# Moving eight tiles of the row gather from the Pool queue's indirect DMAs to row-by-row DMAs on the SP queue

A Trainium2 kernel in raw Bass, reviewed for correctness before it was run.

## The reference

~~~python
import numpy as np
import jax
import jax.numpy as jnp
def _softmax(x, axis=-1):
    return jax.nn.softmax(x, axis=axis)
def _gelu(x):
    return jax.nn.gelu(x, approximate=True)
def _silu(x):
    return jax.nn.silu(x)
def _sigmoid(x):
    return jax.nn.sigmoid(x)
def _layernorm(x, axis=-1, eps=1e-05):
    m = jnp.mean(x, axis=axis, keepdims=True)
    v = jnp.var(x, axis=axis, keepdims=True)
    return (x - m) / jnp.sqrt(v + eps)
def _scatter_add(tgt, idx, src, axis=0):
    return tgt.at[idx].add(src)
def _segment_sum(src, seg, n):
    return jax.ops.segment_sum(src, seg, n)
kernel_name = 'mk_gnn_resnorm_d1_gnn_r32_e8a216'
def setup_inputs(seed: int=0):
    np.random.seed(seed)
    _w = jnp.asarray
    def _rec_inputs():
        import jax
        import jax.numpy as jnp
        _gk = jax.random.key(seed)
        x = -0.0005121 + 1.001 * jax.random.normal(jax.random.fold_in(_gk, 1), (3125, 64), jnp.float32)
        _s = jax.random.randint(jax.random.fold_in(_gk, 2), (25000,), 0, 3125, jnp.int32)
        _d = jax.random.randint(jax.random.fold_in(_gk, 3), (25000,), 0, 3125, jnp.int32)
        _loop = jnp.arange(3125, dtype=jnp.int32)
        src = jnp.concatenate([_s, _d, _loop])
        dst = jnp.concatenate([_d, _s, _loop])
        _o = jnp.argsort(dst, stable=True)
        src = src[_o]
        dst = dst[_o]
        edge_weight1 = jax.random.uniform(jax.random.fold_in(_gk, 12), (53125, 1), jnp.float32, 0.0, 0.999999)
        return (x, src, dst, edge_weight1)
    x, src, dst, edge_weight1 = _rec_inputs()
    def _L0_gnn_setup():
        import jax, jax.numpy as jnp
        import numpy as np
        N_NODES = 50000
        N_EDGES = 25000
        NODE_NF = 64
        HIDDEN_NF = 128
        def _linear_params(key, fan_in, fan_out):
            kw, kb = jax.random.split(key)
            bound = 1.0 / np.sqrt(fan_in)
            W = jax.random.uniform(kw, (fan_in, fan_out), minval=-bound, maxval=bound, dtype=jnp.float32)
            b = jax.random.uniform(kb, (fan_out,), minval=-bound, maxval=bound, dtype=jnp.float32)
            return (W, b)
        key = jax.random.key(seed)
        ks = jax.random.split(key, 8)
        h = jax.random.normal(ks[0], (N_NODES, NODE_NF), dtype=jnp.float32)
        row = jax.random.randint(ks[1], (N_EDGES,), 0, N_NODES)
        col = jax.random.randint(ks[2], (N_EDGES,), 0, N_NODES)
        dist = jax.random.uniform(ks[3], (N_EDGES, 1), dtype=jnp.float32)
        eW1, eb1 = _linear_params(ks[4], 2 * NODE_NF + 1, HIDDEN_NF)
        eW2, eb2 = _linear_params(ks[5], HIDDEN_NF, HIDDEN_NF)
        nW1, nb1 = _linear_params(ks[6], HIDDEN_NF + NODE_NF, HIDDEN_NF)
        nW2, nb2 = _linear_params(ks[7], HIDDEN_NF, NODE_NF)
        return {'h': h, 'row': row, 'col': col, 'dist': dist, 'eW1': eW1, 'eb1': eb1, 'eW2': eW2, 'eb2': eb2, 'nW1': nW1, 'nb1': nb1, 'nW2': nW2, 'nb2': nb2}
    _L0_gnn_all = _L0_gnn_setup()
    _L0_gnn_in = {k: v for k, v in _L0_gnn_all.items() if k in ('eW1', 'eb1', 'eW2', 'eb2', 'nW1', 'nb1', 'nW2', 'nb2')}
    del _L0_gnn_all
    return {'x': x, 'src': src, 'dst': dst, 'edge_weight1': edge_weight1, 'L0_gnn_eW1': _L0_gnn_in['eW1'], 'L0_gnn_eb1': _L0_gnn_in['eb1'], 'L0_gnn_eW2': _L0_gnn_in['eW2'], 'L0_gnn_eb2': _L0_gnn_in['eb2'], 'L0_gnn_nW1': _L0_gnn_in['nW1'], 'L0_gnn_nb1': _L0_gnn_in['nb1'], 'L0_gnn_nW2': _L0_gnn_in['nW2'], 'L0_gnn_nb2': _L0_gnn_in['nb2']}
def reference(x, src, dst, edge_weight1, L0_gnn_eW1, L0_gnn_eb1, L0_gnn_eW2, L0_gnn_eb2, L0_gnn_nW1, L0_gnn_nb1, L0_gnn_nW2, L0_gnn_nb2):
    import jax
    import jax.numpy as jnp
    def _L0_gnn_ref(h, row, col, dist, eW1, eb1, eW2, eb2, nW1, nb1, nW2, nb2):
        import jax, jax.numpy as jnp
        import numpy as np
        N_NODES = 50000
        N_EDGES = 25000
        NODE_NF = 64
        HIDDEN_NF = 128
        def _linear_params(key, fan_in, fan_out):
            kw, kb = jax.random.split(key)
            bound = 1.0 / np.sqrt(fan_in)
            W = jax.random.uniform(kw, (fan_in, fan_out), minval=-bound, maxval=bound, dtype=jnp.float32)
            b = jax.random.uniform(kb, (fan_out,), minval=-bound, maxval=bound, dtype=jnp.float32)
            return (W, b)
        edge_in = jnp.concatenate([h[row], h[col], dist], axis=1)
        e = jax.nn.silu(edge_in @ eW1 + eb1)
        e = jax.nn.silu(e @ eW2 + eb2)
        agg = jax.ops.segment_sum(e, row, num_segments=h.shape[0])
        node_in = jnp.concatenate([h, agg], axis=1)
        out = jax.nn.silu(node_in @ nW1 + nb1) @ nW2 + nb2
        return out
    x = _layernorm(x + _L0_gnn_ref(x, src, dst, edge_weight1, L0_gnn_eW1, L0_gnn_eb1, L0_gnn_eW2, L0_gnn_eb2, L0_gnn_nW1, L0_gnn_nb1, L0_gnn_nW2, L0_gnn_nb2), axis=-1)
    return x
_drawn_inputs = setup_inputs
def setup_inputs(seed=0):
    import zlib
    import numpy as np
    out = dict(_drawn_inputs(seed))
    spreads = {}
    factors = {'edge_weight1': 39.441, 'L0_gnn_nb1': 4.257}
    for name, (base, spread) in spreads.items():
        noise = np.random.default_rng([zlib.crc32(name.encode()), seed]).standard_normal(out[name].shape)
        drawn = base * np.exp(spread * noise) if base else spread * noise
        out[name] = jnp.asarray(drawn.astype(out[name].dtype))
    for name, factor in factors.items():
        out[name] = (out[name] * factor).astype(out[name].dtype)
    return out
~~~

## The kernel before

This version passed the check below.

Parts that the change does not touch are left out, as marked.

~~~python
from contextlib import ExitStack
import concourse.bass as bass
from concourse import mybir
F32 = mybir.dt.float32
BF16 = mybir.dt.bfloat16
I32 = mybir.dt.int32
ALU = mybir.AluOpType
ACT = mybir.ActivationFunctionType
AX = mybir.AxisListType
ENG = mybir.EngineType
NODES, NF, HID = 3125, 64, 128
EDGES = 53125
LO = 125
WIN = NODES // LO
EP = 125
ECOL = EDGES // EP
SLOT = 128
GT = 4
SPLITS = 3
EPS = 1e-5
ROUND = 1.5 * 2.0 ** 23
LOAD = [50, 30, 40, 46, 52, 52, 52, 52, 51]
CHUNKS = len(LOAD)
COL0 = [sum(LOAD[:k]) for k in range(CHUNKS)]
EVEN = [n + n % 2 for n in LOAD]
LEFT = WIN * (SLOT - 1)
# ... lines 27 to 29 left out
FULL = [full_tiles(k) for k in range(CHUNKS)]
COLS = [n + WIN for n in FULL]
SURE = [-(-(EP * sum(LOAD[:k + 1]) - LEFT) // SLOT) for k in range(CHUNKS)]
FLUSH = EDGES // SLOT
TILES = FLUSH + WIN
GROUPS = TILES // GT
TABLE = 512
CMAX, NMAX, BATCH = max(COLS), max(EVEN), 6
V = 4
HALF = WIN // 2 + 1
WSPLIT = [(0, HALF), (HALF, WIN)]
RING = 6
ENC = 8192
TAG = 1 << 29
assert sum(LOAD) == ECOL and TILES % GT == 0 and all(n % 2 == 0 for n in LOAD[:-1]) and V * CMAX <= 512
assert all(EP * COL0[k] // SLOT + FULL[k] <= TABLE for k in range(CHUNKS)) and EP * max(LOAD) + SLOT <= 8000
def chunk_of(g):
    for k in range(CHUNKS):
        if GT * (g + 1) <= SURE[k]:
# ... lines 49 to 52 left out
MATCH, SCAN, TOTAL, OFFSET, SUM, SLOTS, DEST, WINDOW, SORT, READ, CARRY, CLOSE, ENCODE, NODE_X, RESIDUAL = (
    "match", "scan", "total", "offset", "sum", "slots", "dest", "window", "sort", "read", "carry", "close", "encode",
    "node_x", "residual")
VECTOR, TENSOR = {}, {}
# ... lines 57 to 63 left out
def plan():
# ... lines 65 to 88 left out
    for k in range(4, CHUNKS):
# ... lines 90 to 99 left out
        at(VECTOR, a + 5, (SUM, k, 1))
        at(TENSOR, a + 6, (CARRY, k, 0))
        at(VECTOR, a + 6, (WINDOW, k, 0), (SLOTS, k, 0))
        steps = [21, 21, 22, 23, 23, 24, 25, 25, 26] if k == 4 else list(range(a + 6, a + 6 + len(batches(k))))
        sorts(k, *steps)
        last = steps[-1]
        at(TENSOR, last, (CLOSE, k, 0))
        at(VECTOR, last + 2, (READ, k, 0))
    for n in range(6):
        at(TENSOR, 84 + 2 * n, (NODE_X, n, 0))
    for i in range(4):
        at(VECTOR, 85 + 2 * i, (RESIDUAL, 0, i))
plan()
assert all((READ, k, 0) in sum((VECTOR.get(s, []) for s in range(SURE[k - 1] // GT - 1)), []) for k in range(1, CHUNKS))
CODED = {0: (0, COL0[1]), 1: (COL0[1], COL0[2]), 2: (COL0[2], COL0[3]), 3: (COL0[3], COL0[4]), 4: (COL0[4], ECOL)}
CODED_STEP = {3: 2, 8: 3, 10: 4}
CARRY_AT = {s: k for s, parts in TENSOR.items() for name, k, i in parts if name == CARRY}
BAT0 = [sum(len(batches(j)) for j in range(k)) for k in range(CHUNKS)]
FLUSH_GROUP = FLUSH // GT
SPANS = [(max(0, GT * n - FLUSH % GT), GT * n + GT - FLUSH % GT) for n in range(TILES // GT - FLUSH_GROUP)]
assert SPANS[-1][1] == WIN
PAIRS = [(b, min(b + 2, WIN)) for b in range(0, WIN, 2)]
PAIR_SPANS = [(a, min(a + 4, len(PAIRS))) for a in range(0, len(PAIRS), 4)]
PARTS = [(s, b, min(b + 4, WIN)) for s in range(1, SPLITS) for b in range(0, WIN, 4)]
USE_PQ = len(PAIR_SPANS)
USE_PARTS = USE_PQ + len(PAIRS)
USES = USE_PARTS + len(PARTS)
def part_use(s, b1):
    if s == 0:
        return USE_PQ + (b1 + 1) // 2 - 1
    return USE_PARTS + PARTS.index((s, (b1 - 1) // 4 * 4, b1))
OUT_SPANS = [(0, SPANS[1][1])] + SPANS[2:]
OUTS = len(OUT_SPANS)
LAST_SPLIT = [(0, 13), (13, 21), (21, WIN)]
ACT_SQUARES = (0, 1, 3)
ROWS = [(0, 112), (112, LO)]
def build(nc, x, src, dst, edge_weight, eW1, eb1, eW2, eb2, nW1, nb1, nW2, nb2, out):
    with ExitStack() as ctx:
        def sb(name, shape, dt=F32):
            return ctx.enter_context(nc.sbuf_tensor(name, shape, dt))
        def ps(name, shape, dt=F32):
            return ctx.enter_context(nc.psum_tensor(name, shape, dt))
        def sem(name):
            return ctx.enter_context(nc.semaphore(name))
        q_table = nc.dram_tensor("q_table", [NODES, HID], F32).ap()
        iota_i = sb("iota_i", [128, 512], I32)
        part_i = sb("part_i", [128, 1], I32)
        dest_i = sb("dest_i", [1, V, WIN], I32)
        iota_f = sb("iota_f", [128, 512])
        iota0_b = sb("iota0_b", [128, 128], BF16)
        iota1_b = sb("iota1_b", [128, 128], BF16)
        iota_w = sb("iota_w", [EP, WIN, 2], BF16)
        dest_c = sb("dest_c", [1, V, WIN])
        part_f = sb("part_f", [128, 1])
        four_p = sb("four_p", [128, 1])
        ident_f = sb("ident_f", [128, 128])
        ident_b = sb("ident_b", [128, 128], BF16)
        minus_b = sb("minus_b", [128, 128], BF16)
        pick_b = sb("pick_b", [SPLITS, SPLITS * SPLITS], BF16)
        before = sb("before", [128, 128])
        ones = sb("ones", [128, 128])
        ones3 = sb("ones3", [SPLITS, 128], BF16)
        w1_sb = sb("w1_sb", [2 * NF, 2, 2, HID])
# ... lines 163 to 172 left out
        x_sb = sb("x_sb", [LO, WIN * NF])
        xT = sb("xT", [2 * NF, len(PAIRS), LO])
        q_in_sb = sb("q_in_sb", [128, WIN * HID])
        q_sb = q_in_sb[0:LO, :].rearrange("p (b f) -> p b f", b=WIN)
# ... lines 177 to 186 left out
        enc_i = sb("enc_i", [EP, V - 1, ECOL], I32)
        enc_t = sb("enc_t", [EP, 2, ECOL], I32)
        load = sb("load", [EP, ECOL, V, 2], BF16)
        in_win = sb("in_win", [EP, WIN * NMAX], BF16)
        count = sb("count", [EP, WIN * NMAX], BF16)
        place = [sb(f"place{i}", [EP, WIN * (NMAX // 2)]) for i in range(2)]
        slot, tile, up, whole, delta = (sb(n, [EP, NMAX]) for n in ("slot", "tile", "up", "whole", "delta"))
        col2 = sb("col2", [EP, NMAX, 2], BF16)
        row2 = sb("row2", [EP, NMAX, 2], BF16)
# ... lines 196 to 201 left out
        upto_col = sb("upto_col", [WIN, 1])
        ge = sb("ge", [WIN, CMAX])
        queue_f = sb("queue_f", [1, CHUNKS + 1])
        queue_i = sb("queue_i", [1, CHUNKS + 1], I32)
        dest_hot = sb("dest_hot", [V * WIN, V, CMAX], BF16)
        rest = sb("rest", [128, V, WIN], BF16)
        restT = sb("restT", [V * WIN, 128], BF16)
        row_hot = sb("row_hot", [EP, 2, BATCH, SLOT], BF16)
        col_hot = sb("col_hot", [EP, 2, BATCH, CMAX], BF16)
        load_hot = sb("load_hot", [EP, 2, BATCH, V, CMAX], BF16)
        lo_i, low_i, w_i = (sb(n, [128, CMAX], I32) for n in ("lo_i", "low_i", "w_i"))
        w_rest = sb("w_rest", [128, 3, CMAX])
        lo2 = sb("lo2", [128, TABLE, 2], BF16)
        w_parts = sb("w_parts", [128, TABLE, SPLITS], BF16)
        q_index = sb("q_index", [128, TABLE], I32)
        p_at = sb("p_at", [1, TABLE], I32)
        agg_at = sb("agg_at", [1, TABLE], I32)
        q_rows = sb("q_rows", [128, RING, GT, HID])
        hot = sb("hot", [128, 3, GT, 128], BF16)
        hot32 = sb("hot32", [128, 4, GT, LO])
        hotT = sb("hotT", [128, 2, GT * 128], BF16)
        h1 = sb("h1", [128, 2, GT * 128])
        e2 = sb("e2", [128, 2, GT * 128])
        hT = sb("hT", [HID, 4, GT * LO])
        hT_first = sb("hT_first", [HID, LO])
        hid_sb = sb("hid_sb", [HID, 2, GT * LO])
        n2_sum = sb("n2_sum", [HID, 1])
        yc = x_sb[:].rearrange("p (b f) -> p b f", b=WIN)
        square = sb("square", [LO, NF])
        squared = sb("squared", [LO, GT, NF])
        stat = sb("stat", [LO, 4, WIN])
        eps_sb = sb("eps_sb", [LO, 1])
        sort_ps = [ps(f"sort_ps{i}", [128, V, 128]) for i in range(2)]
        turn_ps = ps("turn_ps", [128, 512])
        hotT_ps = turn_ps[:, 0:256].bitcast(BF16)
        restT_ps = turn_ps[0:V * WIN, 256:320].bitcast(BF16)
        flat_ps = [t[:].rearrange("p v c -> p (v c)") for t in sort_ps]
        earlier_ps = [t[0:EP, 0:WIN] for t in flat_ps]
        all_ps = [t[0:EP, 32:32 + WIN] for t in flat_ps]
        dest_ps = [t[0:V * WIN, 64:65] for t in flat_ps]
        upto_ps = [t[0:WIN, 66:67] for t in flat_ps]
        window_ps = [t[0:1, 128:256] for t in flat_ps]
        pre_ps = [ps(f"pre_ps{i}", [128, 512]) for i in range(2)]
        e_ps = [ps(f"e_ps{i}", [128, 512]) for i in range(2)]
        seg_ps = ps("seg_ps", [128, 512])
        y_banks = [e_ps[1], turn_ps, pre_ps[0], e_ps[0], turn_ps, pre_ps[0]]
        hid_banks = [flat_ps[0], flat_ps[1]] * 3 + [pre_ps[1]]
        work_ps = [pre_ps[0], pre_ps[1], e_ps[0], e_ps[1]]
        names = ("src_in src_rest_in dst_in w_landed x_in w1_in b2_in_sem w2_in nodes_in iotas_ready fills_ready zeros_ready "
                 "v_done ident_ready consts_ready agg_clear work_ready work_read wc_in "
                 "b2_ps_ready b2_copied q_stored enc_ready load_ready "
                 "totals_ready offsets_ready dest_ready dests_ready upto_ready window_ready window_read rest_ready restT_ready "
                 "to_ready hots_ready sort_mm sorted_ready index_ready sort_read w_split w_full w_parted "
                 "hot_ready w_placed hotT_ps_ready hotT_ready hot32_ready pre_ready h1_ready e_ready e2_ready seg_ready "
                 "agg_added agg_whole hx_ps_ready hx_ready x_centred hid_ps_ready hid_summed hid_ready y_ready y_read ln_var ln_squares ln_sd ln_done out_stored").split()
        (src_in, src_rest_in, dst_in, w_landed, x_in, w1_in, b2_in_sem, w2_in, nodes_in, iotas_ready, fills_ready, zeros_ready,
         v_done, ident_ready, consts_ready, agg_clear, work_ready, work_read, wc_in,
         b2_ps_ready, b2_copied, q_stored, enc_ready, load_ready,
         totals_ready, offsets_ready, dest_ready, dests_ready, upto_ready, window_ready, window_read, rest_ready, restT_ready,
         to_ready, hots_ready, sort_mm, sorted_ready, index_ready, sort_read, w_split, w_full, w_parted,
         hot_ready, w_placed, hotT_ps_ready, hotT_ready, hot32_ready, pre_ready, h1_ready, e_ready, e2_ready, seg_ready,
         agg_added, agg_whole, hx_ps_ready, hx_ready, x_centred, hid_ps_ready, hid_summed, hid_ready, y_ready, y_read, ln_var, ln_squares, ln_sd, ln_done, out_stored) = (
            sem(n) for n in names)
        rows_in = [sem(f"rows_in{i}") for i in range(RING)]
        HOTS = 1 + V
        FILLS = 7
        def table(t, t0, n, width):
            flat = t[:].rearrange("p t e -> p (t e)")
            at = slice(t0 * width, (t0 + n) * width) if isinstance(t0, int) else bass.ds(t0 * width, n * width)
            return flat[:, at].rearrange("p (t e) -> p t e", e=width)
        def windows_of(t, n):
            b0, b1 = SPANS[n]
            return t[:, 0:(b1 - b0) * LO].rearrange("p (b l) -> p b l", b=b1 - b0)
        block = ctx.enter_context(nc.Block())
        @block.sync
        def _(sp):
            def load_nodes(c0, c1, landed):
                for a, b in ROWS:
                    sp.dma_start(src_i[a:b, c0:c1], src.rearrange("(p t) -> p t", p=EP)[a:b, c0:c1]).then_inc(landed, 16)
            load_nodes(*CODED[0], src_in)
            for a, b in ROWS:
                sp.dma_start(w_in[a:b, :], edge_weight.rearrange("(p t) o -> p (t o)", p=EP)[a:b, :]).then_inc(w_landed, 16)
            for a, b in ROWS:
                sp.dma_start(dst_i[a:b, :], dst.rearrange("(p t) -> p t", p=EP)[a:b, :]).then_inc(dst_in, 16)
            load_nodes(COL0[1], ECOL, src_rest_in)
            sp.dma_start(eb1_sb[:], eb1.rearrange("(f a) -> f a", a=1)).then_inc(w2_in, 16)
            sp.dma_start(bw_in[:, 0, :], eb2.rearrange("(a f) -> a f", a=1)).then_inc(b2_in_sem, 16)
            sp.dma_start(bw_in[:, 1, :], eW1[2 * NF:2 * NF + 1, :]).then_inc(b2_in_sem, 16)
            sp.dma_start(w2_sb[:], eW2).then_inc(w2_in, 16)
            for e in range(2):
                sp.dma_start(n1x_sb[NF * e:NF * e + NF, e, :], nW1[0:NF, :]).then_inc(nodes_in, 16)
            sp.dma_start(n1a_sb[:], nW1[NF:NF + HID, :]).then_inc(nodes_in, 16)
            sp.dma_start(nb1_sb[:], nb1.rearrange("(f a) -> f a", a=1)).then_inc(nodes_in, 16)
            sp.dma_start(n2_sb[:], nW2).then_inc(nodes_in, 16)
            sp.dma_start(nb2_sb[:], nb2.rearrange("(a f) -> a f", a=1).to_broadcast([LO, NF])).then_inc(nodes_in, 16)
            q_rows_out = q_table.rearrange("(p b) f -> p b f", b=WIN)
            for n0, n1 in ((0, 7), (7, len(PAIRS))):
                sp.wait_ge(work_read, USE_PQ + n1)
                b0, b1 = PAIRS[n0][0], PAIRS[n1 - 1][1]
                for a, b in ROWS:
                    sp.dma_start(q_rows_out[a:b, b0:b1, :], q_sb[a:b, b0:b1, :]).then_inc(q_stored, 16)
            sp.wait_ge(b2_copied, SPLITS)
            sp.dma_start(p_table[LO:128].rearrange("p b s f -> p b (s f)"),
                         bw_part[:, 1].rearrange("p s f -> p (s f)").unsqueeze(1).to_broadcast([SPLITS, WIN, SPLITS * HID])) \
                .then_inc(wc_in, 16)
            for i, (b0, b1) in enumerate(LAST_SPLIT):
                sp.wait_ge(ln_done, i + 1)
                for a, b in ROWS:
                    sp.dma_start(out.rearrange("(p b) f -> p b f", b=WIN)[a:b, b0:b1, :],
                                 yc[a:b, b0:b1, :]).then_inc(out_stored, 16)
            sp.wait_ge(out_stored, 32 * len(LAST_SPLIT))
        @block.scalar
        def _(act):
            A = nc.scalar
            for a, b in ROWS:
                act.dma_start(x_sb[a:b, :], x.rearrange("(p b) f -> p (b f)", b=WIN)[a:b, :]).then_inc(x_in, 16)
            for e in range(2):
                act.dma_start(w1_sb[NF * e:NF * e + NF, :, e, :],
                              eW1[0:2 * NF, :].rearrange("(q p) f -> p q f", q=2)).then_inc(w1_in, 16)
            def clear(t):
                A.activation(t[:], ones[:, 0:1].to_broadcast([HID, NODES]), ACT.Copy, scale=0.0).then_inc(agg_clear, 1)
            act.wait_ge(fills_ready, 1)
            clear(agg[0])
            def twice(values):
                return values.unsqueeze(2).to_broadcast([EP, values.shape[1], 2])
            def high(t, a, b):
                return t[:, a:b].bitcast(BF16).rearrange("p (c e) -> p c e", e=2)[:, :, 1]
            def load_twice(v, a, b):
                t = w_in if v == 0 else enc_i[:, v - 1, :]
                A.activation(load[:, a:b, v, :], twice(high(t, a, b)), ACT.Copy).then_inc(load_ready, 1)
            def load_coded(k):
# ... lines 333 to 398 left out
            def place_weights(g):
                act.wait_ge(hot_ready, g + 1)
                if g == 0 or chunk_of(g) != chunk_of(g - 1):
                    act.wait_ge(w_parted, chunk_of(g) + 1)
                A.activation(hot[:, g % 3, :, LO:128], w_parts[:, GT * g:GT * g + GT, :], ACT.Copy).then_inc(w_placed, 1)
            def convert(g):
# ... lines 405 to 407 left out
            def turned(g):
                act.wait_ge(hotT_ps_ready, g + 1)
                if g >= 2:
                    act.wait_ge(pre_ready, g - 1)
                if g in CARRY_AT:
                    A.activation(restT[:], restT_ps, ACT.Copy).then_inc(restT_ready, 1)
                A.activation(hotT[:, g % 2, :], hotT_ps, ACT.Copy).then_inc(hotT_ready, 1)
            def silu1(m):
                act.wait_ge(pre_ready, m + 1)
                if m >= 2:
                    act.wait_ge(e_ready, m - 1)
# ... lines 419 to 424 left out
            def node_x(n):
                b0, b1 = SPANS[n]
                act.wait_ge(hx_ps_ready, n + 1)
                act.wait_ge(q_stored, 64)
                A.activation(hx[:, b0 * LO:b1 * LO], hid_banks[n][:, 0:(b1 - b0) * LO], ACT.Copy).then_inc(hx_ready, 1)
            def hidden(n):
                b0, b1 = SPANS[n]
                if n == 0:
                    act.wait_ge(nodes_in, 96)
                if n < 6:
                    act.wait_ge(hid_summed, n + 1)
                    before_silu = hid_sb[:, n % 2, :]
                else:
                    act.wait_ge(hid_ps_ready, n + 1)
                    before_silu = hid_banks[n]
                if n >= 5:
                    act.wait_ge(y_ready, n - 4)
                A.activation(hT[:, n % 4, 0:(b1 - b0) * LO] if n else hT_first[:], before_silu[:, 0:(b1 - b0) * LO], ACT.Silu,
                             bias=nb1_sb[:, 0:1]).then_inc(hid_ready, 1)
            def squares(i):
                act.wait_ge(y_read, i + 1)
                for b in range(*OUT_SPANS[i]):
                    summed = sum(OUT_SPANS[j][1] - OUT_SPANS[j][0] for j in ACT_SQUARES if j < i) + b - OUT_SPANS[i][0]
                    act.wait_ge(ln_var, summed)
                    A.activation(square[:], yc[:, b, :], ACT.Square, accum_out=stat[:, 1, b:b + 1]).then_inc(ln_var, 1)
            def deviation(i):
                b0, b1 = LAST_SPLIT[i]
                act.wait_ge(ln_var, sum(OUT_SPANS[j][1] - OUT_SPANS[j][0] for j in ACT_SQUARES if OUT_SPANS[j][1] <= b1))
                act.wait_ge(ln_squares, sum(1 for j in range(OUTS) if j not in ACT_SQUARES and OUT_SPANS[j][1] <= b1))
                A.activation(stat[:, 2, b0:b1], stat[:, 1, b0:b1], ACT.Sqrt, bias=eps_sb[:, 0:1],
                             scale=1.0 / NF).then_inc(ln_sd, 1)
            place_weights(0)
            turned(0)
# ... lines 458 to 492 left out
        def _(pool):
            P = nc.gpsimd
# ... lines 495 to 497 left out
            fills = [(ones[:], 1.0), (ones3[:], 1.0), (run_prev[:], 0.0), (carried[:], 0.0), (win_b[:, ECOL:ECOL + 1], -1.0),
                     (queue_f[:], 0.0), (eps_sb[:], EPS)]
            zeros = [(w1_sb[NF:2 * NF, :, 0, :], 0.0), (w1_sb[0:NF, :, 1, :], 0.0), (xT[NF:2 * NF, len(PAIRS) - 1, :], 0.0),
                     (n1x_sb[NF:2 * NF, 0, :], 0.0), (n1x_sb[0:NF, 1, :], 0.0)]
            P.memset(fills[0][0], 1.0).then_inc(fills_ready, 1)
            pool.wait_ge(fills_ready, 1)
            for n, (t, value) in enumerate(zeros):
                pool.wait_ge(zeros_ready, n)
                P.memset(t, value).then_inc(zeros_ready, 1)
            pool.wait_ge(zeros_ready, len(zeros))
            for n, (t, value) in enumerate(fills):
                if n:
                    pool.wait_ge(fills_ready, n)
                    P.memset(t, value).then_inc(fills_ready, 1)
            pool.wait_ge(q_stored, 64)
            for g in range(GROUPS):
                if g == 0 or chunk_of(g) != chunk_of(g - 1):
                    pool.wait_ge(index_ready, chunk_of(g) + 1)
                if g >= RING:
                    pool.wait_ge(pre_ready, g - RING + 1)
                for j in range(GT):
                    P.indirect_dma_start(
                        q_rows[:, g % RING, j, :], None, q_table,
                        bass.IndirectOffsetOnAxis(ap=q_index[:, GT * g + j:GT * g + j + 1], axis=0)
                    ).then_inc(rows_in[g % RING], 16)
        @block.tensor
        def _(pe):
            def mm(o, lhsT, rhs, start, stop, **kw):
                return nc.tensor.matmul(o, lhsT, rhs, start=start, stop=stop, **kw)
            def sort(k, i):
                c, n = COLS[k], BAT0[k] + i
                a, m = batches(k)[i]
                if i == 0:
                    pe.wait_ge(window_read, k + 1)
                pe.wait_ge(hots_ready, HOTS * n + HOTS)
                for b in range(m):
                    last = mm(sort_ps[k % 2][:, :, 0:c], row_hot[:, n % 2, b, :], load_hot[:, n % 2, b, :, 0:c],
                              a + b == 0, k == 0 and a + b == LOAD[k] - 1)
                last.then_inc(sort_mm, 1)
            def part(name, k, i):
                if name == OFFSET:
                    pe.wait_ge(totals_ready, k + 1)
                    mm(earlier_ps[k % 2], before[0:EP, 0:EP], total[:], True, True)
                    mm(all_ps[k % 2], ones[0:EP, 0:EP], total[:], True, True).then_inc(offsets_ready, 1)
                elif name == DEST:
                    pe.wait_ge(dest_ready, k + 1)
                    mm(upto_ps[k % 2], tiles_upto[0:1, :], ones[0:1, 0:1], True, True)
                    mm(dest_ps[k % 2], dest_row[:].rearrange("p v b -> p (v b)"), ones[0:1, 0:1], True, True).then_inc(dests_ready, 1)
                elif name == WINDOW:
                    pe.wait_ge(upto_ready, k + 1)
                    mm(window_ps[k % 2][:, 0:FULL[k]], ones[0:WIN - 1, 0:1], ge[0:WIN - 1, 0:FULL[k]], True, True) \
                        .then_inc(window_ready, 1)
                elif name == SORT:
# ... lines 551 to 568 left out
            for q, (b0, b1) in enumerate(PAIRS):
                n = b1 - b0
                pe.wait_ge(work_read, max(q // 4, USE_PQ + q - 4) + 1)
                mm(work_ps[(USE_PQ + q) % 4][0:LO, 0:2 * n * HID].rearrange("p (q b f) -> p q b f", q=2, b=n),
                   xT[0:n * NF, q, :], w1_sb[0:n * NF, :, 0:n, :], True, True).then_inc(work_ready, 1)
                if q == 3:
                    pe.wait_ge(consts_ready, 1)
# ... lines 576 to 597 left out
            for s in range(SPLITS):
                if s:
                    p_parts(1)
                    pe.wait_ge(b2_copied, s)
                last = mm(seg_ps[0:SPLITS, 0:2 * HID], ones[0:1, 0:SPLITS], bw_in[:].rearrange("p a f -> p (a f)"), True, s == 0)
                for t in range(s):
                    last = mm(seg_ps[0:SPLITS, 0:2 * HID], minus_b[0:SPLITS, 0:SPLITS], bw_part[:, :, t, :], False, t == s - 1)
                last.then_inc(b2_ps_ready, 1)
            sort(0, 0)
            pe.wait_ge(b2_copied, SPLITS)
            for s in range(SPLITS):
                last = mm(seg_ps[0:SPLITS, 2 * HID:3 * HID], pick_b[:, SPLITS * s:SPLITS * (s + 1)], bw_part[:, 0, s, :],
                          s == 0, s == SPLITS - 1)
            last.then_inc(b2_ps_ready, 1)
            for i in range(1, len(batches(0))):
                sort(0, i)
                if i in (1, 3, 5, 7):
                    p_parts(1)
            def turn(g):
                pe.wait_ge(w_placed, g + 1)
                if g >= 1:
                    pe.wait_ge(hotT_ready, g)
                for j in range(GT):
                    last = nc.tensor.transpose(hotT_ps[:, j * 128:(j + 1) * 128], hot[:, g % 3, j, :], ident_b[:])
                if g in CARRY_AT:
                    pe.wait_ge(rest_ready, CARRY_AT[g])
                    last = nc.tensor.transpose(restT_ps, rest[:].rearrange("p v b -> p (v b)"), ident_b[:])
                last.then_inc(hotT_ps_ready, 1)
            p_flat = p_table[:].rearrange("p b s f -> p (b s f)")
            def first_layer(m):
                if m == 0 or chunk_of(m) != chunk_of(m - 1):
                    pe.wait_ge(w_split, chunk_of(m) + 1)
                windows = nc.values_load_multi_w_load_instructions(
                    p_at[0:1, GT * m:GT * m + GT], engines=(ENG.PE,), min_val=0, max_val=(WIN - 1) * SPLITS * HID,
                    skip_runtime_bounds_check_because="a window's number is a count of 24 comparisons")[1]
                pe.wait_ge(rows_in[m % RING], 16 * GT * (m // RING + 1))
                pe.wait_ge(hotT_ready, m + 1)
                if m >= 2:
                    pe.wait_ge(h1_ready, m - 1)
                for j in range(GT):
                    o = pre_ps[m % 2][:, j * 128:(j + 1) * 128]
                    mm(o, q_rows[:, m % RING, j, :], ident_f[:], True, False, is_transpose=True)
                    for s in range(SPLITS):
                        last = mm(o, p_flat[:, bass.ds(windows[j] + s * HID, HID)],
                                  hotT[:, m % 2, j * 128:(j + 1) * 128], False, s == SPLITS - 1)
                last.then_inc(pre_ready, 1)
            def second_layer(m):
                pe.wait_ge(h1_ready, m + 1)
                if m >= 2:
                    pe.wait_ge(e2_ready, m - 1)
                mm(e_ps[m % 2][:], ones3[:], b2_rows[:].rearrange("p j f -> p (j f)"), True, False)
                for j in range(GT):
                    last = mm(e_ps[m % 2][:, j * HID:(j + 1) * HID], h1[:, m % 2, j * 128:(j + 1) * 128], w2_sb[:],
                              False, j == GT - 1)
                last.then_inc(e_ready, 1)
            def segment(m):
                pe.wait_ge(e2_ready, m + 1)
                pe.wait_ge(hot32_ready, m + 1)
                if m >= 1:
                    pe.wait_ge(agg_added, m * GT)
                for j in range(GT):
                    last = mm(seg_ps[:, j * LO:(j + 1) * LO], e2[:, m % 2, j * HID:(j + 1) * HID],
                              hot32[:, m % 4, j, :], True, True)
                last.then_inc(seg_ready, 1)
            def x_part(n, stop):
# ... lines 663 to 665 left out
                for first in firsts:
                    q0, q1 = first // 2, (b1 - 1 - first) // 2 + first // 2 + 1
                    last = mm(out[:, first - b0:b1 - b0:2, :], n1x_sb[:, first % 2, :], xT[:, q0:q1, :],
                              first == firsts[0], stop and first == firsts[-1])
                return last
            def node_x(n):
                pe.wait_ge(w_parted, CHUNKS)
                pe.wait_ge(nodes_in, 96)
                pe.wait_ge(zeros_ready, 5)
                if n >= 2:
                    pe.wait_ge(hx_ready, n - 1)
                x_part(n, True).then_inc(hx_ps_ready, 1)
            def hidden(n):
                b0, b1 = SPANS[n]
                if n < 2:
                    pe.wait_ge(hx_ready, 6)
                elif n < 6:
                    pe.wait_ge(hid_summed, n - 1)
                pe.wait_ge(agg_whole, n + 1)
                pe.wait_ge(agg_added, GT * (FLUSH_GROUP + n + 1))
                mm(hid_banks[n][:, 0:(b1 - b0) * LO], n1a_sb[:], agg[0][:, b0 * LO:b1 * LO], n < 6, True) \
                    .then_inc(hid_ps_ready, 1)
            def node_out(i):
                b0, b1 = OUT_SPANS[i]
                n = i + 1
                pe.wait_ge(hid_ready, n + 1)
                if i == 0:
                    pe.wait_ge(x_centred, 1)
                if i >= 4:
                    pe.wait_ge(y_read, i - 2)
                for b in range(b0, b1):
                    at = b - SPANS[n][0]
                    h = hT_first[:] if at < 0 else hT[:, n % 4, at * LO:(at + 1) * LO]
                    last = mm(y_banks[i][0:LO, (b - b0) * NF:(b - b0 + 1) * NF], h, n2_sb[:], True, True)
                last.then_inc(y_ready, 1)
            p_parts(3)
            part(OFFSET, 1, 0)
# ... lines 703 to 712 left out
            for m in range(GROUPS):
# ... lines 714 to 721 left out
                if m == GROUPS - 1:
                    pe.wait_ge(y_read, 1)
                second_layer(m)
                n = m - FLUSH_GROUP - 2
# ... lines 726 to 739 left out
        def _(dve):
            D = nc.vector
# ... lines 742 to 752 left out
            then(D.tensor_copy(iota_f[:], iota_i[:]))
            D.tensor_scalar(ident_f[:], iota_f[:, 0:128], part_f[:, 0:1], None, ALU.is_equal).then_inc(ident_ready, 1)
            mark(D.tensor_scalar(before[:], iota_f[:, 0:128], part_f[:, 0:1], None, ALU.is_gt))
            mark(D.tensor_copy(iota0_b[:], iota_f[:, 0:128]))
# ... lines 757 to 877 left out
            def residual(i):
# ... lines 879 to 888 left out
                else:
                    D.scalar_tensor_tensor(yc, stat[:, 3, :].unsqueeze(2).to_broadcast(wide), -1.0 / NF, yc,
                                           ALU.mult, ALU.add).then_inc(x_centred, 1)
            starts = {}
            def queue(k):
# ... lines 894 to 897 left out
                return starts.get(k, 0)
            def pairs(ap):
                return ap.rearrange("p v (a b) -> p v a b", b=2)
            def sort(k, i):
# ... lines 902 to 920 left out
            def read_sorted(k):
# ... lines 922 to 929 left out
                if k == 0:
                    dve.wait_ge(sort_mm, len(batches(0)))
                else:
                    dve.wait_ge(sorted_ready, k)
                    dve.wait_ge(w_parted, k)
                for t0, size, cols in where:
# ... lines 936 to 938 left out
                    if cols != where[-1][2]:
                        then(ins)
                ins.then_inc(index_ready, 1)
                mark(D.tensor_scalar(lo_i[:, 0:c], bits[3][:, 0:c], 16, 0xFFF, ALU.logical_shift_right, ALU.bitwise_and))
                then(D.tensor_scalar(low_i[:, 0:c], bits[2][:, 0:c], 12, 0xFFF0, ALU.logical_shift_right, ALU.bitwise_and))
# ... lines 944 to 965 left out
            def add_segments(m):
                if m <= FLUSH_GROUP:
# ... lines 968 to 971 left out
                    for j in range(GT):
                        if m * GT + j >= 2:
                            dve.wait_ge(agg_added, m * GT + j - 1)
                        o = agg[j % 2][:, bass.ds(windows[j], LO)]
                        D.tensor_tensor(o, o, seg_ps[:, j * LO:(j + 1) * LO], ALU.add).then_inc(agg_added, 1)
                else:
                    dve.wait_ge(agg_whole, m - FLUSH_GROUP + 1)
                    dve.wait_ge(seg_ready, m + 1)
                    for j in range(GT):
                        o = agg[0][:, (GT * m + j - FLUSH) * LO:(GT * m + j - FLUSH + 1) * LO]
                        D.tensor_tensor(o, o, seg_ps[:, j * LO:(j + 1) * LO], ALU.add).then_inc(agg_added, 1)
            def merge(n):
                b0, b1 = SPANS[n]
                dve.wait_ge(agg_added, GT * (FLUSH_GROUP + 1))
                o = agg[0][:, b0 * LO:b1 * LO]
                D.tensor_tensor(o, o, agg[1][:, b0 * LO:b1 * LO], ALU.add).then_inc(agg_whole, 1)
            def add_x(n):
                b0, b1 = SPANS[n]
                if n < 2:
                    dve.wait_ge(hx_ready, 6)
                else:
                    dve.wait_ge(hid_ready, n - 1)
                dve.wait_ge(hid_ps_ready, n + 1)
                D.tensor_tensor(hid_sb[:, n % 2, 0:(b1 - b0) * LO], hid_banks[n][:, 0:(b1 - b0) * LO], hx[:, b0 * LO:b1 * LO],
                                ALU.add).then_inc(hid_summed, 1)
            def add_out(i):
                b0, b1 = OUT_SPANS[i]
                w = b1 - b0
                if i == 0:
                    dve.wait_ge(x_centred, 1)
                dve.wait_ge(y_ready, i + 1)
                D.tensor_tensor(yc[:, b0:b1, :], yc[:, b0:b1, :],
                                y_banks[i][0:LO, 0:w * NF].rearrange("p (b f) -> p b f", b=w), ALU.add).then_inc(y_read, 1)
            def squares(i):
                b0, b1 = OUT_SPANS[i]
                dve.wait_ge(y_read, i + 1)
                then(D.tensor_tensor(squared[:, 0:b1 - b0, :], yc[:, b0:b1, :], yc[:, b0:b1, :], ALU.mult))
                D.tensor_reduce(stat[:, 1, b0:b1], squared[:, 0:b1 - b0, :], AX.X, ALU.add).then_inc(ln_squares, 1)
                dve.wait_ge(ln_squares, sum(1 for j in range(i + 1) if j not in ACT_SQUARES))
            def scale(i):
                b0, b1 = LAST_SPLIT[i]
                dve.wait_ge(ln_sd, i + 1)
                then(D.reciprocal(stat[:, 0, b0:b1], stat[:, 2, b0:b1]))
                D.tensor_tensor(yc[:, b0:b1, :], yc[:, b0:b1, :],
                                stat[:, 0, b0:b1].unsqueeze(2).to_broadcast([LO, b1 - b0, NF]), ALU.mult).then_inc(ln_done, 1)
            dve.wait_ge(fills_ready, FILLS)
            dve.wait_ge(src_in, 32)
# ... lines 1019 to 1063 left out
_INS = ["x", "src", "dst", "edge_weight1", "L0_gnn_eW1", "L0_gnn_eb1", "L0_gnn_eW2", "L0_gnn_eb2",
        "L0_gnn_nW1", "L0_gnn_nb1", "L0_gnn_nW2", "L0_gnn_nb2"]
def kernel(**inputs):
# ... lines 1067 to 1072 left out
    for name in _INS:
        a = _np.ascontiguousarray(inputs[name])
        arrays[f"in_{name}_dram"] = a
        args.append(nc.dram_tensor(f"in_{name}_dram", a.shape, _mybir.dt.from_np(a.dtype), kind="ExternalInput").ap())
    args.append(nc.dram_tensor("out_0_dram", (NODES, NF), _mybir.dt.float32, kind="ExternalOutput").ap())
# ... lines 1078 to 1081 left out
~~~

## The change

The Pool engine issues one indirect DMA per tile of 128 edges, and the change relieves it of one tile in each of eight groups listed in `SP_GROUPS`. For those tiles SP writes the index column to a DRAM scratch row, reads it back into one partition, and loads the indices four at a time into registers. It then issues 128 single-row DMAs from `q_table` into a double-buffered `sp_rows`. TensorE takes the fourth tile of those groups from `sp_rows`, and the counts on `rows_in` are reduced to match.

~~~diff
--- before.py
+++ after.py
@@ -114,8 +114,10 @@
 CODED = {0: (0, COL0[1]), 1: (COL0[1], COL0[2]), 2: (COL0[2], COL0[3]), 3: (COL0[3], COL0[4]), 4: (COL0[4], ECOL)}
 CODED_STEP = {3: 2, 8: 3, 10: 4}
 CARRY_AT = {s: k for s, parts in TENSOR.items() for name, k, i in parts if name == CARRY}
 BAT0 = [sum(len(batches(j)) for j in range(k)) for k in range(CHUNKS)]
+SP_GROUPS = [22, 33, 46, 58, 71, 84, 96, 108]
+LOADS = 4
 FLUSH_GROUP = FLUSH // GT
 SPANS = [(max(0, GT * n - FLUSH % GT), GT * n + GT - FLUSH % GT) for n in range(TILES // GT - FLUSH_GROUP)]
 assert SPANS[-1][1] == WIN
 PAIRS = [(b, min(b + 2, WIN)) for b in range(0, WIN, 2)]
@@ -140,8 +142,9 @@
         def ps(name, shape, dt=F32):
             return ctx.enter_context(nc.psum_tensor(name, shape, dt))
         def sem(name):
             return ctx.enter_context(nc.semaphore(name))
+        index_table = nc.dram_tensor("index_table", [len(SP_GROUPS), 128], I32).ap()
         q_table = nc.dram_tensor("q_table", [NODES, HID], F32).ap()
         iota_i = sb("iota_i", [128, 512], I32)
         part_i = sb("part_i", [128, 1], I32)
         dest_i = sb("dest_i", [1, V, WIN], I32)
@@ -216,8 +219,10 @@
         q_index = sb("q_index", [128, TABLE], I32)
         p_at = sb("p_at", [1, TABLE], I32)
         agg_at = sb("agg_at", [1, TABLE], I32)
         q_rows = sb("q_rows", [128, RING, GT, HID])
+        sp_index = sb("sp_index", [1, 2, 128], I32)
+        sp_rows = sb("sp_rows", [128, 2, HID])
         hot = sb("hot", [128, 3, GT, 128], BF16)
         hot32 = sb("hot32", [128, 4, GT, LO])
         hotT = sb("hotT", [128, 2, GT * 128], BF16)
         h1 = sb("h1", [128, 2, GT * 128])
@@ -252,20 +257,22 @@
                  "b2_ps_ready b2_copied q_stored enc_ready load_ready "
                  "totals_ready offsets_ready dest_ready dests_ready upto_ready window_ready window_read rest_ready restT_ready "
                  "to_ready hots_ready sort_mm sorted_ready index_ready sort_read w_split w_full w_parted "
                  "hot_ready w_placed hotT_ps_ready hotT_ready hot32_ready pre_ready h1_ready e_ready e2_ready seg_ready "
-                 "agg_added agg_whole hx_ps_ready hx_ready x_centred hid_ps_ready hid_summed hid_ready y_ready y_read ln_var ln_squares ln_sd ln_done out_stored").split()
+                 "agg_added agg_whole hx_ps_ready hx_ready x_centred hid_ps_ready hid_summed hid_ready y_ready y_read ln_var ln_squares ln_sd ln_done out_stored index_out index_back sp_landed").split()
         (src_in, src_rest_in, dst_in, w_landed, x_in, w1_in, b2_in_sem, w2_in, nodes_in, iotas_ready, fills_ready, zeros_ready,
          v_done, ident_ready, consts_ready, agg_clear, work_ready, work_read, wc_in,
          b2_ps_ready, b2_copied, q_stored, enc_ready, load_ready,
          totals_ready, offsets_ready, dest_ready, dests_ready, upto_ready, window_ready, window_read, rest_ready, restT_ready,
          to_ready, hots_ready, sort_mm, sorted_ready, index_ready, sort_read, w_split, w_full, w_parted,
          hot_ready, w_placed, hotT_ps_ready, hotT_ready, hot32_ready, pre_ready, h1_ready, e_ready, e2_ready, seg_ready,
-         agg_added, agg_whole, hx_ps_ready, hx_ready, x_centred, hid_ps_ready, hid_summed, hid_ready, y_ready, y_read, ln_var, ln_squares, ln_sd, ln_done, out_stored) = (
+         agg_added, agg_whole, hx_ps_ready, hx_ready, x_centred, hid_ps_ready, hid_summed, hid_ready, y_ready, y_read, ln_var, ln_squares, ln_sd, ln_done, out_stored, index_out, index_back, sp_landed) = (
             sem(n) for n in names)
         rows_in = [sem(f"rows_in{i}") for i in range(RING)]
         HOTS = 1 + V
         FILLS = 7
+        def tiles_of(g):
+            return GT - 1 if g in SP_GROUPS else GT
         def table(t, t0, n, width):
             flat = t[:].rearrange("p t e -> p (t e)")
             at = slice(t0 * width, (t0 + n) * width) if isinstance(t0, int) else bass.ds(t0 * width, n * width)
             return flat[:, at].rearrange("p (t e) -> p t e", e=width)
@@ -303,8 +310,24 @@
             sp.wait_ge(b2_copied, SPLITS)
             sp.dma_start(p_table[LO:128].rearrange("p b s f -> p b (s f)"),
                          bw_part[:, 1].rearrange("p s f -> p (s f)").unsqueeze(1).to_broadcast([SPLITS, WIN, SPLITS * HID])) \
                 .then_inc(wc_in, 16)
+            sp.wait_ge(q_stored, 64)
+            for i, g in enumerate(SP_GROUPS):
+                t = GT * g + GT - 1
+                sp.wait_ge(index_ready, chunk_of(g) + 1)
+                sp.dma_start(index_table[i:i + 1, :].rearrange("a p -> p a"), q_index[:, t:t + 1]).then_inc(index_out, 16)
+                sp.wait_ge(index_out, 16 * (i + 1))
+                sp.dma_start(sp_index[:, i % 2, :], index_table[i:i + 1, :]).then_inc(index_back, 16)
+                sp.wait_ge(index_back, 16 * (i + 1))
+                if i >= 2:
+                    sp.wait_ge(pre_ready, SP_GROUPS[i - 2] + 1)
+                for r in range(0, 128, LOADS):
+                    rows = nc.values_load_multi_w_load_instructions(
+                        sp_index[0:1, i % 2, r:r + LOADS], engines=(ENG.SP,), min_val=0, max_val=NODES - 1,
+                        skip_runtime_bounds_check_because="a node's number, or 0 where a tile has no edge")[1]
+                    for j in range(LOADS):
+                        sp.dma_start(sp_rows[r + j:r + j + 1, i % 2, :], q_table[bass.ds(rows[j], 1), :]).then_inc(sp_landed, 16)
             for i, (b0, b1) in enumerate(LAST_SPLIT):
                 sp.wait_ge(ln_done, i + 1)
                 for a, b in ROWS:
                     sp.dma_start(out.rearrange("(p b) f -> p b f", b=WIN)[a:b, b0:b1, :],
@@ -514,9 +537,9 @@
                 if g == 0 or chunk_of(g) != chunk_of(g - 1):
                     pool.wait_ge(index_ready, chunk_of(g) + 1)
                 if g >= RING:
                     pool.wait_ge(pre_ready, g - RING + 1)
-                for j in range(GT):
+                for j in range(tiles_of(g)):
                     P.indirect_dma_start(
                         q_rows[:, g % RING, j, :], None, q_table,
                         bass.IndirectOffsetOnAxis(ap=q_index[:, GT * g + j:GT * g + j + 1], axis=0)
                     ).then_inc(rows_in[g % RING], 16)
@@ -629,15 +652,18 @@
                     pe.wait_ge(w_split, chunk_of(m) + 1)
                 windows = nc.values_load_multi_w_load_instructions(
                     p_at[0:1, GT * m:GT * m + GT], engines=(ENG.PE,), min_val=0, max_val=(WIN - 1) * SPLITS * HID,
                     skip_runtime_bounds_check_because="a window's number is a count of 24 comparisons")[1]
-                pe.wait_ge(rows_in[m % RING], 16 * GT * (m // RING + 1))
+                pe.wait_ge(rows_in[m % RING], 16 * sum(tiles_of(n) for n in range(m % RING, m + 1, RING)))
+                if m in SP_GROUPS:
+                    pe.wait_ge(sp_landed, 16 * 128 * (SP_GROUPS.index(m) + 1))
                 pe.wait_ge(hotT_ready, m + 1)
                 if m >= 2:
                     pe.wait_ge(h1_ready, m - 1)
                 for j in range(GT):
                     o = pre_ps[m % 2][:, j * 128:(j + 1) * 128]
-                    mm(o, q_rows[:, m % RING, j, :], ident_f[:], True, False, is_transpose=True)
+                    rows = q_rows[:, m % RING, j, :] if j < tiles_of(m) else sp_rows[:, SP_GROUPS.index(m) % 2, :]
+                    mm(o, rows, ident_f[:], True, False, is_transpose=True)
                     for s in range(SPLITS):
                         last = mm(o, p_flat[:, bass.ds(windows[j] + s * HID, HID)],
                                   hotT[:, m % 2, j * 128:(j + 1) * 128], False, s == SPLITS - 1)
                 last.then_inc(pre_ready, 1)
~~~

## The check

The check is the build for the chip, then a run in the instruction-level simulator with its race detector on. The run must end, and the outputs must be finite and agree with the reference within bounds. The ways it can end:

A. it passes
B. a data race: two accesses to the same memory (SBUF, PSUM or DRAM) that nothing orders, a PSUM bank conflict among them
C. a semaphore race: a wait that different increments can meet, or an increment or clear that is not ordered with a wait and can change what the wait sees
D. deadlock or hang: instructions wait on each other for ever, whether the build finds the cycle, the simulator stops, or the run times out
E. NaN or inf turns up in an output or on the way
F. wrong values: finite, but they differ from the reference by more than the check allows
G. a read of memory that was never written or still holds another tile's data, or an access out of bounds
H. the build refuses the kernel: no space, an operand or instruction that the hardware rules do not allow, or a check of the builder such as low-precision accumulation
I. the chip stops the program with an error

## The review, before the run

**Pool ring.** `tiles_of(g)` gives 3 for SP groups and 4 otherwise. The PE waits on `16 * sum(tiles_of(n) for n in range(m % RING, m + 1, RING))`, which matches what Pool adds to that slot. The next use of a slot still waits for `pre_ready` of its previous group, so no two uses overlap. Safe.

**Index source.** SURE evaluates to 25, 54, 93, 138, 189, 239, 290, 341, 391. Groups 22, 33, 46, 58, 71, 84 are therefore the last groups of chunks 2 to 7, and 96 and 108 lie in chunk 8. Their tiles 91, 135, 187, 235, 287, 339 are below the SURE of their chunk, so a later chunk does not rewrite them. SP waits for `index_ready` as Pool does. Safe.

**Index round trip.** Each `index_table` row is used once. `index_out` and `index_back` are each waited to their full running count before the next DMA on that semaphore starts, so no two of its increments are in flight together. `sp_index[:, i % 2, :]` is rewritten two trips later, after SP's own register loads in program order. Shapes are [128,1] to [128,1], and [1,128] to [1,128]. Safe.

**`sp_rows` reuse.** From `i >= 2`, SP waits for `pre_ready` of `SP_GROUPS[i - 2] + 1`. That follows the PE transposes which read the same half. Write after read is safe.

**`q_table` reads.** SP waits for `q_stored` at 64, the full count. Registers are bounded by `NODES - 1`. Safe.

**Deadlock.** On `pre_ready`, trip i waits only for a PE group whose rows were issued two trips earlier, and it waits for `index_ready` as Pool does. The final stores come after the loop, and nothing feeding the loop needs them. Safe.

**Space.** The new tiles add about 2 KiB per partition. A rough sum puts the kernel near 200 kB, under about 208 KiB usable. Probably fits.

**`sp_landed`, the least trusted place.** All eight trips increment this one semaphore, 128 DMAs of 16 each, or 2048 per trip. The PE waits for `16 * 128 * (SP_GROUPS.index(m) + 1)`. That threshold identifies trip i only if trip i+1's DMAs cannot run before the PE has passed the wait or the rows of all trips up to i have landed.

As far as these two guards go: "SP never waits for `sp_landed` itself, and the buffer guard reaches back two trips, so two trips may be in flight together."

Take trips 0 and 1. Trip 1 has no `pre_ready` guard and needs only `index_ready` at 4, from READ of chunk 3. The planner's assertion puts that READ in a step below `SURE[2] // GT - 1` = 22. It is planned before the PE needs group 22, so it is not ordered behind the PE's wait for 2048.

Up to 256 row DMAs, worth 4096, can then be issued while the PE waits for 2048. Increments from group 33's rows can then reach `sp_landed` before the PE has passed its wait for group 22.

Later pairs are alike: trip 7 waits for `pre_ready` at 85, not for group 96's rows to be read.

Sharing the SP queue does not repair this. The Trainium skill's "DMA: Bandwidth & Descriptors" page says completion is not FIFO per issuing engine, and asks for one semaphore per in-flight slot rather than per stream. The original gather follows that rule with `rows_in[g % RING]`; the new path has two buffers and one semaphore.

In simulated time group 22's rows probably land early, so values may come out right. A race detector that asks which increments can meet the wait should object. It might instead report the PE's read of `sp_rows` as a data race.

**Numerics.** The same fp32 rows reach the same transpose, so no new rounding appears.

**Remaining doubt.** The simulator may treat one queue's DMAs as completing in order. The builder may also dislike register-addressed DMAs on SP, or a count as large as 16384.

Chances: A 21%, B 9%, C 58%, D 2%, E 1%, F 1%, G 2%, H 5%, I 1%.

Forecast: C

## The result

The version failed with a semaphore race.

~~~text
SemaphoreRace: PE (I-13720) waits for semaphore $169 sp_landed >= 2048, which can be met by SP (I-97) (incremented it to 16), SP (I-102) (incremented it to 32), SP (I-107) (incremented it to 48), SP (I-112) (incremented it to 64), SP (I-126) (incremented it to 80), SP (I-131) (incremented it to 96), SP (I-136) (incremented it to 112), SP (I-141) (incremented it to 128), SP (I-155) (incremented it to 144), SP (I-160) (incremented it to 160), SP (I-165) (incremented it to 176), SP (I-170) (incremented it to 192), SP (I-184) (incremented it to 208), SP (I-189) (incremented it to 224), SP (I-194) (incremented it to 240), SP (I-199) (incremented it to 256), SP (I-213) (incremented it to 272), SP (I-218) (incremented it to 288), SP (I-223) (incremented it to 304), SP (I-228) (incremented it to 320), SP (I-242) (incremented it to 336), SP (I-247) (incremented it to 352), SP (I-252) (incremented it to 368), SP (I-257) (incremented it to 384), SP (I-271) (incremented it to 400), SP (I-276) (incremented it to 416), SP (I-281) (incremented it to 432), SP (I-286) (incremented it to 448), SP (I-300) (incremented it to 464), SP (I-305) (incremented it to 480), SP (I-310) (incremented it to 496), SP (I-315) (incremented it to 512), SP (I-329) (incremented it to 528), SP (I-334) (incremented it  [cut]
~~~

## The repair

A later version passed the same check. Against the failing version:

~~~diff
--- before.py
+++ after.py
@@ -252,27 +252,28 @@
         y_banks = [e_ps[1], turn_ps, pre_ps[0], e_ps[0], turn_ps, pre_ps[0]]
         hid_banks = [flat_ps[0], flat_ps[1]] * 3 + [pre_ps[1]]
         work_ps = [pre_ps[0], pre_ps[1], e_ps[0], e_ps[1]]
         names = ("src_in src_rest_in dst_in w_landed x_in w1_in b2_in_sem w2_in nodes_in iotas_ready fills_ready zeros_ready "
                  "v_done ident_ready consts_ready agg_clear work_ready work_read wc_in "
                  "b2_ps_ready b2_copied q_stored enc_ready load_ready "
                  "totals_ready offsets_ready dest_ready dests_ready upto_ready window_ready window_read rest_ready restT_ready "
                  "to_ready hots_ready sort_mm sorted_ready index_ready sort_read w_split w_full w_parted "
                  "hot_ready w_placed hotT_ps_ready hotT_ready hot32_ready pre_ready h1_ready e_ready e2_ready seg_ready "
-                 "agg_added agg_whole hx_ps_ready hx_ready x_centred hid_ps_ready hid_summed hid_ready y_ready y_read ln_var ln_squares ln_sd ln_done out_stored index_out index_back sp_landed").split()
+                 "agg_added agg_whole hx_ps_ready hx_ready x_centred hid_ps_ready hid_summed hid_ready y_ready y_read ln_var ln_squares ln_sd ln_done out_stored index_out index_back").split()
         (src_in, src_rest_in, dst_in, w_landed, x_in, w1_in, b2_in_sem, w2_in, nodes_in, iotas_ready, fills_ready, zeros_ready,
          v_done, ident_ready, consts_ready, agg_clear, work_ready, work_read, wc_in,
          b2_ps_ready, b2_copied, q_stored, enc_ready, load_ready,
          totals_ready, offsets_ready, dest_ready, dests_ready, upto_ready, window_ready, window_read, rest_ready, restT_ready,
          to_ready, hots_ready, sort_mm, sorted_ready, index_ready, sort_read, w_split, w_full, w_parted,
          hot_ready, w_placed, hotT_ps_ready, hotT_ready, hot32_ready, pre_ready, h1_ready, e_ready, e2_ready, seg_ready,
-         agg_added, agg_whole, hx_ps_ready, hx_ready, x_centred, hid_ps_ready, hid_summed, hid_ready, y_ready, y_read, ln_var, ln_squares, ln_sd, ln_done, out_stored, index_out, index_back, sp_landed) = (
+         agg_added, agg_whole, hx_ps_ready, hx_ready, x_centred, hid_ps_ready, hid_summed, hid_ready, y_ready, y_read, ln_var, ln_squares, ln_sd, ln_done, out_stored, index_out, index_back) = (
             sem(n) for n in names)
+        sp_landed = [sem(f"sp_landed{i}") for i in range(2)]
         rows_in = [sem(f"rows_in{i}") for i in range(RING)]
         HOTS = 1 + V
         FILLS = 7
         def tiles_of(g):
             return GT - 1 if g in SP_GROUPS else GT
         def table(t, t0, n, width):
             flat = t[:].rearrange("p t e -> p (t e)")
             at = slice(t0 * width, (t0 + n) * width) if isinstance(t0, int) else bass.ds(t0 * width, n * width)
             return flat[:, at].rearrange("p (t e) -> p t e", e=width)
@@ -320,19 +321,19 @@
                 sp.dma_start(sp_index[:, i % 2, :], index_table[i:i + 1, :]).then_inc(index_back, 16)
                 sp.wait_ge(index_back, 16 * (i + 1))
                 if i >= 2:
                     sp.wait_ge(pre_ready, SP_GROUPS[i - 2] + 1)
                 for r in range(0, 128, LOADS):
                     rows = nc.values_load_multi_w_load_instructions(
                         sp_index[0:1, i % 2, r:r + LOADS], engines=(ENG.SP,), min_val=0, max_val=NODES - 1,
                         skip_runtime_bounds_check_because="a node's number, or 0 where a tile has no edge")[1]
                     for j in range(LOADS):
-                        sp.dma_start(sp_rows[r + j:r + j + 1, i % 2, :], q_table[bass.ds(rows[j], 1), :]).then_inc(sp_landed, 16)
+                        sp.dma_start(sp_rows[r + j:r + j + 1, i % 2, :], q_table[bass.ds(rows[j], 1), :]).then_inc(sp_landed[i % 2], 16)
             for i, (b0, b1) in enumerate(LAST_SPLIT):
                 sp.wait_ge(ln_done, i + 1)
                 for a, b in ROWS:
                     sp.dma_start(out.rearrange("(p b) f -> p b f", b=WIN)[a:b, b0:b1, :],
                                  yc[a:b, b0:b1, :]).then_inc(out_stored, 16)
             sp.wait_ge(out_stored, 32 * len(LAST_SPLIT))
         @block.scalar
         def _(act):
             A = nc.scalar
@@ -649,19 +650,19 @@
             p_flat = p_table[:].rearrange("p b s f -> p (b s f)")
             def first_layer(m):
                 if m == 0 or chunk_of(m) != chunk_of(m - 1):
                     pe.wait_ge(w_split, chunk_of(m) + 1)
                 windows = nc.values_load_multi_w_load_instructions(
                     p_at[0:1, GT * m:GT * m + GT], engines=(ENG.PE,), min_val=0, max_val=(WIN - 1) * SPLITS * HID,
                     skip_runtime_bounds_check_because="a window's number is a count of 24 comparisons")[1]
                 pe.wait_ge(rows_in[m % RING], 16 * sum(tiles_of(n) for n in range(m % RING, m + 1, RING)))
                 if m in SP_GROUPS:
-                    pe.wait_ge(sp_landed, 16 * 128 * (SP_GROUPS.index(m) + 1))
+                    pe.wait_ge(sp_landed[SP_GROUPS.index(m) % 2], 16 * 128 * (SP_GROUPS.index(m) // 2 + 1))
                 pe.wait_ge(hotT_ready, m + 1)
                 if m >= 2:
                     pe.wait_ge(h1_ready, m - 1)
                 for j in range(GT):
                     o = pre_ps[m % 2][:, j * 128:(j + 1) * 128]
                     rows = q_rows[:, m % RING, j, :] if j < tiles_of(m) else sp_rows[:, SP_GROUPS.index(m) % 2, :]
                     mm(o, rows, ident_f[:], True, False, is_transpose=True)
                     for s in range(SPLITS):
                         last = mm(o, p_flat[:, bass.ds(windows[j] + s * HID, HID)],
~~~

## Which parts matter

Each of these was run through the same check:

- only the part of the repair at lines 261 to 261 (from `"agg_added agg_whole hx_ps_ready hx_ready x_centred hid_ps_ready hid_s`) of the failing version: was refused by the build ("ValueError: not enough values to unpack (expected 70, got 69) /   line 1104, in kernel: build(nc, *args) /   line 262, in build: (src_in, src_rest_in, dst_in, w_landed, x_in, w1_in, b2_in_sem, w2_in, nodes_in, iotas_ready, fills_ready, zeros_ready,")
- only the part of the repair at lines 268 to 270 (from `agg_added, agg_whole, hx_ps_ready, hx_ready, x_centred, hid_ps_ready, `) of the failing version: was refused by the build ("ValueError: too many values to unpack (expected 69) /   line 1105, in kernel: build(nc, *args) /   line 262, in build: (src_in, src_rest_in, dst_in, w_landed, x_in, w1_in, b2_in_sem, w2_in, nodes_in, iotas_ready, fills_ready, zeros_ready,")
- the repair without its part at lines 261 to 261 (from `"agg_added agg_whole hx_ps_ready hx_ready x_centred hid_ps_ready hid_s`) of the failing version: was refused by the build ("ValueError: too many values to unpack (expected 69) /   line 1105, in kernel: build(nc, *args) /   line 262, in build: (src_in, src_rest_in, dst_in, w_landed, x_in, w1_in, b2_in_sem, w2_in, nodes_in, iotas_ready, fills_ready, zeros_ready,")
- the repair without its part at lines 268 to 270 (from `agg_added, agg_whole, hx_ps_ready, hx_ready, x_centred, hid_ps_ready, `) of the failing version: was refused by the build ("ValueError: not enough values to unpack (expected 70, got 69) /   line 1104, in kernel: build(nc, *args) /   line 262, in build: (src_in, src_rest_in, dst_in, w_landed, x_in, w1_in, b2_in_sem, w2_in, nodes_in, iotas_ready, fills_ready, zeros_ready,")

## Why

**The lines.** All eight trips of SP's loop increment one semaphore:

`sp.dma_start(sp_rows[r + j:r + j + 1, i % 2, :], q_table[bass.ds(rows[j], 1), :]).then_inc(sp_landed, 16)`

TensorE reads a trip number out of the total:

`pe.wait_ge(sp_landed, 16 * 128 * (SP_GROUPS.index(m) + 1))`

Each trip issues 128 row DMAs worth 16 each, so 2048. The reported threshold 2048 is the value of this formula for index 0, which is group 22.

**The missing order.** The threshold names trip i only if no increment of trip i+1 can arrive before TensorE has passed the wait or the rows of all trips up to i have landed. The only wait in SP's loop on a semaphore that TensorE raises is `sp.wait_ge(pre_ready, SP_GROUPS[i - 2] + 1)`, under `if i >= 2`. It reaches back two trips.

Trip 1 therefore has no `pre_ready` guard. Before its row DMAs SP waits for `index_ready`, which DVE raises, and for the completion of trip 1's own two index DMAs. It waits neither for trip 0's increments of `sp_landed` nor for TensorE to pass its wait.

Up to 256 row DMAs, worth 4096, can thus be issued before TensorE has passed a wait for 2048. In the detector's view some of the 2048 can then come from group 33's rows. The tool says the wait "can be met by" a list of SP increments. The printed list is cut soon after 528, so the increments of the second trip are not visible in it.

The last pair shows the gap in the printed code alone: trip 7 waits for `pre_ready` at 85, while trip 6 serves group 96, and both trips need the same `index_ready` of 9. For the pairs between, the planner's assertion suggests the same; the printed report names only the first wait. The last trip has no successor, so its wait is not exposed in this way.

**What the repair does.** It makes `sp_landed` two semaphores, one per buffer half. SP increments `sp_landed[i % 2]`. TensorE waits on `sp_landed[SP_GROUPS.index(m) % 2]` for `16 * 128 * (SP_GROUPS.index(m) // 2 + 1)`. The next trip on the same semaphore is i+2.

The unchanged `pre_ready` guard already orders that trip. Trip 2 waits for 23. Group 22's last matmul brings `pre_ready` to 23, and it stands after TensorE's wait for 2048 in program order. No increment beyond trip 0's 2048 can then reach that semaphore before the wait has passed. This is a cure, because each threshold can now be met only once all the rows in question have landed.

The repair still lets 128 DMAs of one trip share a semaphore, and it passes. Sharing inside a trip was not the fault, since the wait asks for the full sum. `index_out` and `index_back` are unchanged, and SP waits for their full count before it adds to either again.

**The runs of parts.** All four were refused by the build, because the list of names and the tuple that unpacks it differed in length (70 against 69). They show that the two declaration edits must go together. They do not test the changed `then_inc` and the changed `wait_ge` separately. That these two lines carry the cure follows from the counts above.

Keeping one semaphore and having trip i wait for `pre_ready` at `SP_GROUPS[i - 1] + 1` should also order the increments, at the price of the overlap between two trips (not run).

**Not settled.** The run stopped at the semaphore check, so it does not show whether any value would have been wrong.

## On a chip

It likely does no harm here: SP waits for the full count of a trip's `index_out` DMA, which covers 128 partitions, before it issues that trip's rows, and each engine's increment lands only after that engine's earlier writes, so the rows of the trip before have landed by then. This rests on the Trainium skill's "DMA: Bandwidth & Descriptors" page; the stale reads on trn2 that it reports are of DMAs in flight together on one semaphore, which the rows of neighbouring trips are not here. No chip run is shown, and the timing may often hide it.

## The review in hindsight

The review named the fault and chose the right letter. The deciding step was to ask what the threshold needs in order to mean trip i, and then to compare that with the guard: "SP never waits for `sp_landed` itself, and the buffer guard reaches back two trips, so two trips may be in flight together." It looked only at those two guards: after SP's wait for the next trip's `index_out` the earlier trip's rows have landed, but TensorE need not have passed its wait. The number 2048 for trip 0 matches the wait that the tool reported; 4096 does not appear in the printed part of the report.

It was also right to keep two questions apart. It passed the guard as sufficient for reuse of `sp_rows`, and still rejected it as an order for the semaphore. Setting the new path beside `rows_in[g % RING]` pointed at the form the repair took.

One step was firmer than the printed code allows. That trip 1's `index_ready` is "not ordered behind the PE's wait" was drawn from the planner's assertion, and DVE's main loop is left out. The tool's report bears the conclusion out.

## What to carry to other kernels

When a double buffer is filled by DMAs, check the semaphore's order separately from the buffer's. A guard that reaches back two trips can order the reuse of two buffers and still leave two trips of increments free to meet one cumulative threshold. Give each buffer its own semaphore, and check that the reuse guard is raised by work that stands behind the consumer's wait, so that it also orders the next increments behind that wait. Where many DMAs of one trip share a semaphore, check that the wait asks for their full sum and that nothing else can add to it before then.
